# A change to a kernel

A Trainium2 kernel in raw Bass. Each change is traced through the code before it is run; then its result is given, and at the end why.

## The inputs

From the reference program:

~~~python
kernel_name = 'mk_recurrent_d2_jaxref_r8_ff32b2'
~~~

The reference program's inputs, by name, type and shape:

~~~text
L0_attn_x: float32 [2, 1024, 128]
L0_attn_q_w1: float32 [128, 512]
L0_attn_q_b1: float32 [512]
L0_attn_q_w2: float32 [512, 128]
L0_attn_q_b2: float32 [128]
L0_attn_k_w1: float32 [128, 512]
L0_attn_k_b1: float32 [512]
L0_attn_k_w2: float32 [512, 128]
L0_attn_k_b2: float32 [128]
L0_attn_v_w1: float32 [128, 512]
L0_attn_v_b1: float32 [512]
L0_attn_v_w2: float32 [512, 128]
L0_attn_v_b2: float32 [128]
L0_attn_proj_w: float32 [128, 128]
L0_attn_proj_b: float32 [128]
L0_ffn_weight: float32 [128, 128]
L0_ffn_ln_gamma: float32 [128]
L0_ffn_ln_beta: float32 [128]
L1_attn_Wq: float32 [128, 1024]
L1_attn_Wk: float32 [128, 1024]
L1_attn_Wv: float32 [128, 1024]
L1_attn_W_pre_th: float32 [16, 16]
L1_attn_W_post_th: float32 [16, 16]
L1_attn_mem_k: float32 [16, 4, 64]
L1_attn_mem_v: float32 [16, 4, 64]
L1_attn_head_scale_params: float32 [1, 16, 1, 1]
L1_attn_Wg: float32 [128, 1024]
L1_attn_bg: float32 [1024]
L1_attn_Wo: float32 [1024, 128]
L1_ffn_gate_w: float32 [8, 128]
L1_ffn_down_w: float32 [8, 64, 128]
L1_ffn_down_b: float32 [8, 64]
L1_ffn_up_w: float32 [8, 128, 64]
L1_ffn_up_b: float32 [8, 128]
~~~

## The kernel

This version passes the check below. Parts that the changes do not touch are left out, as marked.

~~~python
from contextlib import ExitStack
import concourse.bass as bass
from concourse import mybir
ALU = mybir.AluOpType
ACT = mybir.ActivationFunctionType
F32 = mybir.dt.float32
BF16 = mybir.dt.bfloat16
I32 = mybir.dt.int32
AX_X = mybir.AxisListType.X
RMAX = bass.bass_isa.ReduceOp.max
RADD = bass.bass_isa.ReduceOp.add
P = 128
# ... lines 13 to 15 left out
def program(nc, A, out, debug=None):
    B, N, D = A["L0_attn_x"].shape
    HID = A["L0_attn_q_w1"].shape[1]
    HT = HID // P
    H = A["L1_attn_W_pre_th"].shape[0]
# ... lines 21 to 28 left out
    IL = P // H
    SPLITS = 3
    KR = SPLITS * SPLITS * DH0
    KW = MEM + N
    TOPK = 64
    with ExitStack() as top:
        def sb(name, shape, dt=F32, ctx=top, side="left"):
            return ctx.enter_context(nc.sbuf_tensor(name, shape, dt, side=side))
        def ps(name, shape, ctx, dt=F32):
            return ctx.enter_context(nc.psum_tensor(name, shape, dt))
        def sem(name, ctx=top):
# ... lines 40 to 44 left out
        ones1 = sb("ones1", [P, P])
        slide = sb("slide", [P, 2 * DH1 - IL])
        kron_pre = sb("kron_pre", [P, H, IL])
        kron_post = sb("kron_post", [P, H, IL])
        ranks1 = sb("ranks1", [P, 24])
        identb = sb("identb", [P, P], BF16)
        hide = sb("hide", [P, 3 * IL], BF16)
# ... lines 52 to 55 left out
        with ExitStack() as ctx:
# ... lines 57 to 109 left out
            def _(sp):
# ... lines 111 to 115 left out
                with nc.allow_non_contiguous_dma("2048 single weights, once"):
                    for i in range(IL):
                        for w, t in (("L1_attn_W_pre_th", wpre), ("L1_attn_W_post_th", wpost)):
                            sp.dma_start(t[i:P:IL, :], A[w].rearrange("h g -> g h")).then_inc(w_in, 16)
# ... lines 120 to 131 left out
            def _(pool):
# ... lines 133 to 136 left out
                nc.gpsimd.iota(icol[:], [[1, 2 * DH1 - IL]], base=IL - DH1, channel_multiplier=0).then_inc(consts, 1)
                nc.gpsimd.iota(irow[:], [[1, IL]], base=0, channel_multiplier=0).then_inc(consts, 1)
                nc.gpsimd.memset(ones1[:], 1.0).then_inc(consts, 1)
# ... lines 140 to 144 left out
            def _(act):
# ... lines 146 to 150 left out
                for q in range(T // 4):
                    act.wait_ge(turned, q + 1)
                    nc.scalar.copy(xnT_all[:, q * 512:(q + 1) * 512], ps_t[:, q, :]).then_inc(xnT_done, 1)
                act.wait_ge(xn2_ready, 1)
                nc.scalar.activation(scratch[:], xq[:], ACT.Abs).then_inc(abs_ready, 1)
                for q in range(T // 4):
                    act.wait_ge(turned, T // 4 + q + 1)
                    nc.scalar.copy(xqT[:, q * 512:(q + 1) * 512], ps_t[:, q, :]).then_inc(xqT_done, 1)
# ... lines 159 to 164 left out
            def _(dve):
# ... lines 166 to 223 left out
                nc.vector.tensor_tensor(xq[:], xq[:], lnb[:].unsqueeze(1).to_broadcast([P, T, D]),
                                        ALU.add).then_inc(xn2_ready, 1)
# ... lines 226 to 263 left out
        def at_least(eng, s, value):
            if not isinstance(value, int) or value > 0:
                eng.wait_ge(s, value)
        def fresh(ctx, *names, also=()):
            sems = [sem(n, ctx) for n in names]
            with nc.Block() as reset:
                @reset.gpsimd
                def _(pool):
                    for s in list(also) + sems:
                        pool.sem_clear(s)
            return sems
        with nc.Fori(0, B) as batch, ExitStack() as per_batch:
# ... lines 276 to 279 left out
            with ExitStack() as layer0:
# ... lines 281 to 284 left out
                with ExitStack() as ctx:
# ... lines 286 to 306 left out
                    with nc.Block() as block:
# ... lines 308 to 399 left out
                        def _(dve):
# ... lines 401 to 405 left out
                            for s, (m, c) in enumerate(STEPS):
# ... lines 407 to 418 left out
                                else:
                                    nc.vector.tensor_tensor(
                                        va[:, 4 * c:4 * c + 4, :, 0:DH0], o.rearrange("p (t h d) -> p t h d", t=4, d=DH0),
                                        b2v[:].rearrange("p (h d) -> p h d", d=DH0).unsqueeze(1)
                                        .to_broadcast([P, 4, H, DH0]), ALU.add).then_inc(out_read, 1)
                with ExitStack() as ctx:
# ... lines 425 to 442 left out
                    with nc.Block() as block:
# ... lines 444 to 541 left out
                        def _(act):
# ... lines 543 to 550 left out
                            def copy_sums(u):
                                act.wait_ge(pv_ready, u * 2 + 2)
                                nc.scalar.copy(ot_sb[:], ot[:]).then_inc(ot_copied, 1)
# ... lines 554 to 621 left out
            with ExitStack() as ctx:
# ... lines 623 to 627 left out
                pb = sb("pb", [P, D], ctx=ctx)
# ... lines 629 to 648 left out
                pa = ps("pa1", [P, 2, 512], ctx)
# ... lines 650 to 659 left out
                with nc.Block() as block:
# ... lines 661 to 736 left out
                    def _(act):
                        for q in range(2):
                            act.wait_ge(turned, q + 1)
                            nc.scalar.copy(aoT[:, q * 512:(q + 1) * 512], pa[:, q, :]).then_inc(copied, 1)
                        for q, dst in enumerate((dwT, uwT)):
                            act.wait_ge(turned, q + 3)
                            nc.scalar.copy(dst[:], pa[:, q, :]).then_inc(copied, 1)
                        act.wait_ge(std_in, 1)
                        nc.scalar.activation(std[:], mv[:, :, 1], ACT.Sqrt).then_inc(std_out, 1)
                        for q in range(2):
                            act.wait_ge(turned, q + 5)
                            nc.scalar.copy(xnT[:, MEM + q * 512:MEM + (q + 1) * 512], pa[:, q, :]).then_inc(copied, 1)
# ... lines 749 to 849 left out
            with ExitStack() as ctx:
# ... lines 851 to 881 left out
                with nc.Block() as block:
# ... lines 883 to 967 left out
                    def _(act):
# ... lines 969 to 976 left out
                        for h in range(HALVES + LATE):
                            for m in range(4):
                                u = 4 * h + m
                                if u < U:
# ... lines 981 to 985 left out
                                    nc.scalar.copy(place(u), shaped(u, pq[:, u % 2, :])).then_inc(copied, 1)
# ... lines 987 to 1044 left out
            def before(f, s):
                return sum(UT * f(g) for g in range(s))
            n_pieces = [len(pieces(s)) for s in range(G)]
            n_copies = [len(copies_of(s)) for s in range(G)]
            again_row = sb("again_row", [P, 2], ctx=per_batch)
            again_any = sb("again_any", [P, 1], ctx=per_batch)
            again_int = sb("again_int", [P, 1], I32, ctx=per_batch)
            PR = N // (2 * IL)
            PS = PR // G
            GR = 4 * IL
            GROUPS = N // GR
            AHEAD = 3
            SOUGHT = range(12, PR)
# ... lines 1058 to 1066 left out
            def wide(p):
                return MEM + 2 * IL * (p + 1)
            def cuts(w):
                k = -(-w // 512)
                at = [w * i // k for i in range(k + 1)]
                return list(zip(at[:-1], at[1:]))
            def lean(w):
                return 1.1 * (0.30 + 0.10 * max(0.0, min(1.0, (KW - w) / 850.0)) ** 1.5)
            def on_vector(p, k):
                return k == 1
            def sought(p):
                return 2 * (p - SOUGHT[0])
            def keys_of(g):
# ... lines 1080 to 1087 stand in the diff
                g = AHEAD + i // 2
                return [(g, i % 2, k) for k in range(len(keys_of(g)))] if i >= 0 and g < GROUPS else []
            with ExitStack() as ctx:
                aT = sb("aT", [P, VB, UT, P], ctx=ctx)
                qg = sb("qg", [P, 2, PAIRS, GR], ctx=ctx)
                dstage = sb("dstage", [P, 2, 2, 512], ctx=ctx)
                dots = sb("dots", [P, 3, KW], ctx=ctx)
                xs = sb("xs", [P, 4, 2, KW], ctx=ctx)
# ... lines 1096 to 1100 left out
                sample = sb("sample", [P, 4, 2, 8], ctx=ctx)
                rm = sb("rm", [P, 4, 3, 2], ctx=ctx)
# ... lines 1103 to 1112 left out
                last = sb("last", [P, PR, 2], ctx=ctx)
                left = sb("left", [P, PR, 2], ctx=ctx)
                kept = sb("kept", [P, PR, 2], ctx=ctx)
                lowest = sb("lowest", [P, PR, 2], ctx=ctx)
                outside = sb("outside", [P, 2], ctx=ctx)
# ... lines 1118 to 1125 stand in the diff
                 masked, p_ready, turned, at_ready, out_saved, outside_ready, outside_sum) = fresh(
                    ctx, "slot0", "slot1", "q_in0", "q_in1", "dots_in0", "dots_in1", "dots_in2", "qk_ready", "staged",
                    "mixed", "xs_ready", "sampled", "start_ready", "moved0", "moved1", "moved2", "moved3",
                    "seen0", "seen1", "seen2", "seen3",
                    "seen4", "left_ready", "pool_step", "ex_ready", "ex_zero", "dve_chain", "masked", "p_ready",
# ... lines 1131 to 1133 left out
                dots_in = (in0, in1, in2)
                moved = (moved0, moved1, moved2, moved3)
                with nc.Block() as block:
                    @block.sync
                    def _(sp):
                        def fetch(g):
                            if g >= GROUPS:
                                return
                            at_least(sp, qk_ready, tiles_to(g - 1, 0, 0) if g >= 2 else 0)
                            sp.dma_start(qg[:, g % 2], qT_dram[:, g]).then_inc(q_in[g % 2], 16)
                        def save(g, half, k):
                            n = tiles_to(g, half, k)
                            c0, c1 = keys_of(g)[k]
                            sp.wait_ge(staged, n + 1)
                            for a in range(2):
                                sp.dma_start(dots_dram[g, 8 * half + a:8 * half + 8:2, :, c0:c1],
                                             dstage[:, n % 2, a, 0:c1 - c0]).then_inc(slot_saved[n % 2], 16)
                        def read(t):
                            if t >= 2 * PR:
                                return
# ... lines 1154 to 1160 stand in the diff
                        def deliver(s):
                            sp.wait_ge(at_ready, copies_to((s + 1) * UT))
                            sp.dma_start(at_dram.rearrange("p (r n) -> p r n", n=N)
                                         [:, :, s * DH1:(s + 1) * DH1], ostage[:]).then_inc(out_saved, 16)
                        with nc.allow_non_contiguous_dma("queries of a group, rows of a unit"):
# ... lines 1166 to 1172 left out
                            for i in range(-3, PR + 1):
# ... lines 1174 to 1188 left out
                    def _(pool):
# ... lines 1190 to 1192 left out
                            ins.then_inc(pool_step, 1)
                            pool.wait_ge(pool_step, n[0])
                        def start(p):
                            if not 0 <= p < PR:
# ... lines 1197 to 1203 stand in the diff
                                ins = nc.gpsimd.tensor_scalar(slope[:, q], slope[:, q],
                                                              -lean(wide(p)) * BEND1 / (TARGET * TARGET) * GROW, None,
                                                              ALU.mult)
                            ins.then_inc(start_ready, 1)
                            pool.wait_ge(start_ready, p + 1)
                        def grow(q, k):
                            new, old = off[:, q, k % 2], off[:, q, (k + 1) % 2]
                            link(nc.gpsimd.tensor_tensor(tmp[:, 1], new, old, ALU.mult))
                            link(nc.gpsimd.tensor_scalar(tmp[:, 1], tmp[:, 1], 0.0, SHORTER / GROW, ALU.is_gt, ALU.add))
                            link(nc.gpsimd.tensor_tensor(slope[:, q], slope[:, q], tmp[:, 1], ALU.mult))
                        def shift(p, k, by, base):
                            q = p % 4
                            link(nc.gpsimd.tensor_tensor(tmp[:, 2], by, slope[:, q], ALU.mult))
                            nc.gpsimd.tensor_tensor(bound[:, q], base, tmp[:, 2], ALU.add).then_inc(moved[k], 1)
                            pool.wait_ge(moved[k], p - SOUGHT[0] + 1)
                        def move0(p):
                            if p not in SOUGHT:
                                return
                            q, w = p % 4, wide(p)
                            pool.wait_ge(seen0, sought(p) + 2)
                            gap = 2 * TARGET - w
                            nc.gpsimd.tensor_scalar(tmp[:, 0], signs[:, q], gap, BEND0 / (4 * BEND1 * GROW),
                                                    ALU.add, ALU.mult)
                            link(nc.gpsimd.tensor_scalar(tmp[:, 1], signs[:, q], gap + 2 * TARGET / BEND0,
                                                         2 * FLOOR0 * TARGET / BEND0, ALU.add, ALU.max))
                            link(nc.gpsimd.tensor_tensor(off[:, q, 0], tmp[:, 0], tmp[:, 1], ALU.mult))
                            shift(p, 0, off[:, q, 0], sample[:, q, :, 7])
                        def move1(p):
# ... lines 1232 to 1235 left out
                            link(nc.gpsimd.tensor_scalar(tmp[:, 0], signs[:, q], TARGET / BEND1, FLOOR1 * TARGET / BEND1,
                                                         ALU.add, ALU.max))
# ... lines 1238 to 1240 left out
                        def move2(p):
# ... lines 1242 to 1245 left out
                            link(nc.gpsimd.tensor_scalar(off[:, q, 0], signs[:, q], 2 * TARGET - w,
                                                         0.5 * GROW * TARGET / BEND1, ALU.add, ALU.mult))
                            grow(q, 0)
                            shift(p, 2, off[:, q, 0], bound[:, q])
                        def move3(p):
                            if p not in SOUGHT:
                                return
                            q, w = p % 4, wide(p)
                            unit = LAST * GROW * TARGET / BEND1
                            pool.wait_ge(seen3, sought(p) + 2)
                            link(nc.gpsimd.tensor_scalar(off[:, q, 1], signs[:, q], 2 * TARGET - w, 0.5 * unit,
                                                         ALU.add, ALU.mult))
# ... lines 1258 to 1261 left out
                        def finish(p):
# ... lines 1263 to 1265 left out
                            link(nc.gpsimd.tensor_scalar(last[:, p, :], last[:, p, :], 2 * TOPK - wide(p) - 0.5, 0.5,
                                                         ALU.add, ALU.mult))
                            link(nc.gpsimd.tensor_scalar(left[:, p, :], last[:, p, :], ROUND, None, ALU.add))
# ... lines 1269 to 1271 left out
                        for i in range(-3, PR):
# ... lines 1273 to 1278 left out
                    @block.tensor
                    def _(pe):
                        def scores(g, half, k):
                            n = tiles_to(g, half, k)
# ... lines 1283 to 1314 stand in the diff
                                return
                            s, t = p // PS, 2 * p + j
                            at = copies_to(t)
                            if first == 0:
                                pe.wait_ge(p_ready, t + 1)
                            for n, ks in list(enumerate(copies_of(s)))[first:end]:
                                b = (at + n) % 2
                                at_least(pe, at_ready, at + n - 1)
                                for m, kb in enumerate(ks):
                                    rows = dict(key_blocks(s))[kb]
                                    mm = nc.tensor.matmul(pc[0:rows, b, m * P:(m + 1) * P],
                                                          ex[:, p % 2, j, first_of[kb]:first_of[kb] + rows], mix[:, j, :],
                                                          start=True, stop=True)
                                mm.then_inc(turned, 1)
                        def weigh(s):
# ... lines 1330 to 1332 left out
                            for r in range(PAIRS):
                                for k, rows in blocks:
                                    for half in range(2):
                                        h = 2 * r + half
                                        mm = nc.tensor.matmul(
                                            pc[half * DH1:(half + 1) * DH1, at % 2, r * DH1:(r + 1) * DH1],
                                            vn[0:rows, k, h * DH1:(h + 1) * DH1],
                                            aT[0:rows, k, :, h * IL:(h + 1) * IL],
                                            start=(k == 0), stop=(k == blocks[-1][0]))
                            mm.then_inc(turned, 1)
                        for g in range(AHEAD):
# ... lines 1344 to 1370 stand in the diff
                        def stage(g, half, k):
                            n = tiles_to(g, half, k)
                            c0, c1 = keys_of(g)[k]
# ... lines 1374 to 1380 stand in the diff
                            q, w = p % 4, wide(p)
                            if j == 0:
                                act.wait_ge(*((start_ready, p + 1) if k == 0 else (moved[k - 1], p - SOUGHT[0] + 1)))
                                if k == 3:
                                    act.wait_ge(seen0, sought(min(p + 1, PR - 1)) + 2)
                                elif k == 2:
                                    at_least(act, seen3, sought(p - 1) + 2 if p - 1 in SOUGHT else 0)
                                    act.wait_ge(seen0, sought(p) + 2)
                                else:
                                    at_least(act, seen2, sought(p - 1) + 2 if p - 1 in SOUGHT else 0)
                            else:
                                act.wait_ge((seen0, None, seen2, seen3)[k], sought(p) + 1)
                            nc.scalar.activation(junk[:, 0:w], xs[:, p % 4, j, 0:w], ACT.Sign, scale=-1.0,
                                                 bias=sample[:, q, j, 7:8] if k == 0 else bound[:, q, j:j + 1],
                                                 accum_out=signs[:, q, j:j + 1]
                                                 ).then_inc((seen0, None, seen2, seen3)[k], 1)
                        def count4(p, j):
                            if p not in SOUGHT:
                                return
                            w = wide(p)
                            act.wait_ge(moved[3], p - SOUGHT[0] + 1)
                            at_least(act, masked, sought(p - 1) + j + 1 if p - 1 in SOUGHT else 0)
                            nc.scalar.activation(below[:, j, 0:w], xs[:, p % 4, j, 0:w], ACT.Sign, scale=-1.0,
                                                 bias=bound[:, p % 4, j:j + 1], accum_out=last[:, p, j:j + 1]
                                                 ).then_inc(seen4, 1)
                        def exps(p, j):
                            if not 0 <= p < PR:
                                return
                            w, t = wide(p), 2 * p + j
# ... lines 1410 to 1414 left out
                            nc.scalar.activation(ex[:, p % 2, j, 0:w], xs[:, p % 4, j, 0:w], ACT.Exp,
                                                 bias=nmax[:, p % 4, j:j + 1]).then_inc(ex_ready, 1)
                        def back(p, j, first, end):
                            if p < 0:
                                return
                            t = 2 * p + j
                            at = copies_to(t)
                            for n, ks in list(enumerate(copies_of(p // PS)))[first:end]:
                                b = (at + n) % 2
                                rows = dict(key_blocks(p // PS))[ks[0]]
                                act.wait_ge(turned, at + n + 1)
                                nc.scalar.copy(aT[0:rows, ks[0]:ks[-1] + 1, t % UT, :],
                                               pc[0:rows, b, 0:len(ks) * P].rearrange("p (k c) -> p k c", c=P)
                                               ).then_inc(at_ready, 1)
# ... lines 1429 to 1438 left out
                        for i in range(-3, PR + 1):
                            tiles = tiles_at(i)
                            count(i + 1, 3, 0)
                            if i > 1 and i % PS == 1:
                                count(i + 1, 3, 1)
                                gather(i // PS - 1)
                                back(i - 1, 0, 0, 1)
                            else:
                                back(i - 1, 0, 0, 1)
                                count(i + 1, 3, 1)
                            back(i - 1, 0, 1, 2)
# ... lines 1450 to 1452 left out
                            back(i - 1, 0, 2, 4)
                            count(i + 2, 2, 1)
                            back(i - 1, 1, 0, 1)
                            count4(i + 1, 0)
                            back(i - 1, 1, 1, 2)
                            count4(i + 1, 1)
                            back(i - 1, 1, 2, 4)
# ... lines 1460 to 1467 left out
                    def _(dve):
                        n = [0]
                        def do(ins):
                            n[0] += 1
# ... lines 1472 to 1498 stand in the diff
                        def count(p):
                            if p not in SOUGHT:
                                return
                            w = wide(p)
                            dve.wait_ge(moved[0], p - SOUGHT[0] + 1)
                            done()
                            for j in range(2):
                                nc.vector.tensor_scalar(wk[:, j, 0:w], xs[:, p % 4, j, 0:w], bound[:, p % 4, j:j + 1],
                                                        TARGET - w, ALU.is_lt, ALU.add,
                                                        accum_out=signs[:, p % 4, j:j + 1]).then_inc(seen1, 1)
# ... lines 1509 to 1511 left out
                        def rounds(src, count):
                            for r in range(count):
                                for j in range(2):
                                    done(1)
                                    do(nc.vector.max(top[:, j, r, :], src[j] if r == 0 else wk[:, j, 0:src[j].shape[1]]))
                                if r < count - 1:
                                    for j in range(2):
                                        done(1)
                                        to = wk[:, j, 0:src[j].shape[1]]
                                        do(nc.vector.match_replace(to, top[:, j, r, :], src[j] if r == 0 else to, -BIG))
                        def mask(p):
                            w = wide(p)
                            dve.wait_ge(seen4, sought(p) + 2)
                            done()
                            for j in range(2):
                                counted(p + 2, j)
                                nc.vector.scalar_tensor_tensor(wk[:, j, 0:w], below[:, j, 0:w], BIG, xs[:, p % 4, j, 0:w],
                                                               ALU.mult, ALU.min).then_inc(masked, 1)
                        def sift(p):
                            w = wide(p)
# ... lines 1532 to 1535 left out
                        def choose(p):
                            for r in range(PICK1 // 8):
                                for j in range(2):
                                    done(1 if r else 0)
                                    src = seg[:, j].rearrange("p s e -> p (s e)") if r == 0 else seg2[:, j]
                                    do(nc.vector.max(top[:, j, r, :], src))
                                if r == 0:
                                    do(nc.vector.tensor_reduce(lowest[:, p, :], seg[:, :, :, 7], AX_X, ALU.max))
                                if r < PICK1 // 8 - 1:
                                    for j in range(2):
                                        done(1)
                                        src = seg[:, j].rearrange("p s e -> p (s e)") if r == 0 else seg2[:, j]
                                        do(nc.vector.match_replace(seg2[:, j], top[:, j, r, :], src, -BIG))
                            dve.wait_ge(left_ready, p - SOUGHT[0] + 1)
                            for j in range(2):
                                done(1)
                                do(nc.vector.scalar_tensor_tensor(
                                    picked[:, j, :], ranks1[:], left[:, p, j:j + 1],
                                    top[:, j].rearrange("p r e -> p (r e)")[:, 0:PICK1], ALU.is_equal, ALU.mult,
                                    accum_out=kept[:, p, j:j + 1]))
                        def keep(p, limit):
                            w = wide(p)
                            for j in range(2):
                                dve.wait_ge(ex_ready, 2 * p + j + 1)
                                done(1)
                                do(nc.vector.scalar_tensor_tensor(ex[:, p % 2, j, 0:w], xs[:, p % 4, j, 0:w], limit[j],
                                                                  ex[:, p % 2, j, 0:w], ALU.is_ge, ALU.mult,
                                                                  accum_out=sc[:, j:j + 1]))
                            done()
                            do(nc.vector.reciprocal(rec[:], sc[:]))
                            done()
                            for j in range(2):
                                t = 2 * p + j
                                if p > 0:
                                    dve.wait_ge(turned, copies_to(t - 2) + n_copies[(p - 1) // PS])
# ... lines 1571 to 1579 stand in the diff
                                choose(i)
                                keep(i, [kept[:, i, j:j + 1] for j in range(2)])
                                continue
                            if i >= 0:
                                if wide(i) >= TOPK:
# ... lines 1585 to 1587 left out
                                    rounds([xs[:, i % 4, j, 0:wide(i)] for j in range(2)], TOPK // 8)
                                keep(i, [top[:, j, 7, 7:8] if wide(i) >= TOPK else -BIG for j in range(2)])
                        first = SOUGHT[0]
                        many = 2 * len(SOUGHT)
                        done()
                        hits = xs[:].rearrange("p a b c -> p (a b c)")[:, 0:many * PICK1]
                        do(nc.vector.tensor_tensor(hits.rearrange("p (u e) -> p u e", e=PICK1),
                                                   left[:, first:PR, :].rearrange("p a b -> p (a b)").unsqueeze(2)
                                                   .to_broadcast([P, many, PICK1]),
                                                   ranks1[:].unsqueeze(1).to_broadcast([P, many, PICK1]), ALU.is_equal))
                        do(nc.vector.tensor_tensor(lowest[:, first:PR, :], lowest[:, first:PR, :], kept[:, first:PR, :],
                                                   ALU.is_gt))
                        do(nc.vector.tensor_tensor(last[:, first:PR, :], last[:, first:PR, :], left[:, first:PR, :],
                                                   ALU.is_gt))
                        done()
                        do(nc.vector.scalar_tensor_tensor(last[:, first:PR, :], kept[:, first:PR, :], 0.0,
                                                          last[:, first:PR, :], ALU.is_le, ALU.mult))
                        done()
                        do(nc.vector.tensor_tensor(lowest[:, first:PR, :], lowest[:, first:PR, :], last[:, first:PR, :],
                                                   ALU.max))
                        done(1)
                        do(nc.vector.reduce_sum(sc[:, 0:1], hits, AX_X))
                        done(1)
                        do(nc.vector.reduce_max(sc[:, 1:2], lowest[:, first:PR, :].rearrange("p a b -> p (a b)"), AX_X))
                        done()
                        do(nc.vector.tensor_scalar(outside[:, 0:1], sc[:, 0:1], float(many), None, ALU.is_lt))
                        do(nc.vector.tensor_copy(outside[:, 1:2], sc[:, 1:2]))
# ... lines 1615 to 1621 stand in the diff
                        do(nc.vector.tensor_copy(again_int[:], again_any[:]))
                        done()
            gate_stage = ExitStack()
            wg = sb("wg", [P, HW], ctx=gate_stage)
            wo = sb("wo", [P, PAIRS, D], ctx=gate_stage)
# ... lines 1627 to 1641 left out
            with ExitStack() as ctx:
# ... lines 1643 to 1645 left out
                dots = sb("again_dots", [P, 2, 512], ctx=ctx)
                xs = sb("again_xs", [P, 2, 2, KW], ctx=ctx)
# ... lines 1648 to 1652 left out
                pa = ps("again_pa2", [P, 2, 512], ctx)
                pb = ps("again_pb2", [P, 2, 512], ctx)
                pc = ps("again_pc2", [P, 2, 512], ctx)
                po = ps("again_po2", [P, PAIRS, DH1], ctx)
# ... lines 1657 to 1661 left out
                with nc.Block() as block:
# ... lines 1663 to 1673 left out
                    def _(pool):
                        with pool.If(again > 0):
# ... lines 1676 to 1678 left out
                            def stage(s, i, j):
# ... lines 1680 to 1682 left out
                                else:
                                    at = before(lambda g: n_pieces[g], s)
                                    back = k if j == 1 else 0
# ... lines 1686 to 1710 left out
                    def _(pe):
                        with pe.If(again > 0):
                            def front(s, i, j):
# ... lines 1714 to 1717 left out
                                for n in range(k + 1):
                                    if n < k:
                                        c0, c1 = cols[n]
# ... lines 1721 to 1728 left out
                                    if n >= 1:
                                        c0, c1 = cols[n - 1]
# ... lines 1731 to 1733 left out
                                        nc.tensor.matmul(pb[:, b, 0:c1 - c0], kron_pre[:].rearrange("p h i -> p (h i)"),
                                                         dots[:, b, 0:c1 - c0], start=True, stop=True).then_inc(mixed, 1)
                            def back(s, i, j):
                                t, k = 2 * i + j, n_copies[s]
                                at = before(lambda g: n_copies[g], s) + t * k
                                pe.wait_ge(p_ready, s * UT + t + 1)
                                for n, ks in enumerate(copies_of(s)):
                                    b = (j * k + n) % 2
                                    at_least(pe, at_ready, at + n - 1)
                                    for m, kb in enumerate(ks):
                                        rows = dict(key_blocks(s))[kb]
                                        mm = nc.tensor.matmul(pc[0:rows, b, m * P:(m + 1) * P],
                                                              ex[:, j, first_of[kb]:first_of[kb] + rows], mix[:, j, :],
                                                              start=True, stop=True)
                                    mm.then_inc(turned, 1)
# ... lines 1749 to 1782 left out
                    def _(act):
                        with act.If(again > 0):
                            def front(s, i, j):
# ... lines 1786 to 1788 left out
                                for n, (c0, c1) in enumerate(pieces(s)):
# ... lines 1790 to 1792 left out
                                    nc.scalar.copy(dots[:, b, 0:c1 - c0], pa[:, b, 0:c1 - c0]).then_inc(dots_ready, 1)
                                    if n == 0:
                                        at_least(act, p_ready, (s * PQ + i - 1) * 2)
                                    act.wait_ge(mixed, at + n + 1)
# ... lines 1797 to 1800 left out
                                    nc.scalar.copy(dst, pb[:, b, 0:c1 - c0]).then_inc(xs_ready, 1)
# ... lines 1802 to 1818 left out
                            def back(s, i, j):
                                t, k = 2 * i + j, n_copies[s]
                                at = before(lambda g: n_copies[g], s) + t * k
                                const = isinstance(i, int)
                                for n, ks in enumerate(copies_of(s)):
                                    b = (j * k + n) % 2
                                    rows = dict(key_blocks(s))[ks[0]]
                                    act.wait_ge(turned, at + n + 1)
                                    if not const:
                                        act.sem_inc(gate_act, 1)
                                    at_u = t if const else bass.ds(t, 1)
                                    src = pc[0:rows, b, 0:len(ks) * P]
                                    dst = (aT[0:rows, ks[0]:ks[-1] + 1, at_u, :])
                                    nc.scalar.copy(dst, src.rearrange("p (k c) -> p k c", c=P)).then_inc(at_ready, 1)
# ... lines 1833 to 1840 left out
                            for s in range(G):
# ... lines 1842 to 1855 left out
                                nc.scalar.copy(qT[:, :, s * DH1:(s + 1) * DH1], po[:]).then_inc(av_done, 1)
                    @block.vector
                    def _(dve):
                        with dve.If(again > 0):
                            CHAIN = 2 * (1 + 8 + 7 + 2)
                            def pair(s, i, parity):
                                n = [parity * CHAIN]
                                w = width[s]
                                def do(ins):
                                    n[0] += 1
                                    return ins.then_inc(step, 1)
                                x = [xs[:, parity, j, 0:w] for j in range(2)]
                                u = [wk[:, j, 0:w] for j in range(2)]
                                for j in range(2):
                                    t = 2 * i + j
                                    dve.wait_ge(xs_ready, before(lambda g: n_pieces[g], s) + (t + 1) * n_pieces[s])
# ... lines 1872 to 1910 left out
            with ExitStack() as ctx:
# ... lines 1912 to 1915 left out
                py = ps("py", [P, 2, 512], ctx)
                with nc.Block() as block:
# ... lines 1918 to 1959 left out
                    def _(dve):
# ... lines 1961 to 1965 left out
                        for q in range(2):
# ... lines 1967 to 1972 left out
                            nc.vector.tensor_tensor(res[:, half, :], res[:, half, :], xb[:, half, :],
                                                    ALU.add).then_inc(res_ready, 1)
# ... lines 1975 to 1987 left out
~~~

## The check

Each version is built for the chip and then run in the instruction-level simulator with its race detector on. The run must end, and the outputs must be finite and agree with the reference within bounds. A version can fail by a data race, a semaphore race, a deadlock, NaN or inf, wrong values, a read of memory that it has not written, or a refusal by the build. The simulator fills memory that was never written with NaN and refuses most reads of bytes that still belong to an earlier tile.

## Change 1, to the kernel above

~~~diff
--- before.py
+++ after.py
@@ -1080,8 +1080,11 @@
                 return cuts(wide(2 * g + 1))
             def tiles_to(g, half, k):
                 return sum(2 * len(keys_of(e)) for e in range(g)) + half * len(keys_of(g)) + k
+            def lots(p):
+                c = cuts(wide(p))
+                return [c] if len(c) < 3 else [c[:1], c[1:]]
             def mixes_to(t):
-                return sum(len(cuts(wide(e // 2))) for e in range(t))
+                return sum(len(lots(e // 2)) for e in range(t))
             def copies_to(t):
                 return sum(n_copies[e // UT] for e in range(t)) + t // UT
             def tiles_at(i):
@@ -1118,8 +1121,8 @@
                 sc = sb("sc", [P, 2], ctx=ctx)
                 rec = sb("rec1", [P, 2], ctx=ctx)
                 mix = sb("mix", [P, 2, P], ctx=ctx)
-                pa = ps("pa2", [P, 2, 2, 512], ctx)
-                pb = ps("pb2", [P, 2, 512], ctx)
+                pa = ps("pa2", [P, 2, 512], ctx)
+                pb = ps("pb2", [P, 2, 2, 512], ctx)
                 pc = ps("pc2", [P, 2, 512], ctx)
                 (slot0, slot1, q_in0, q_in1, in0, in1, in2, qk_ready, staged, mixed, xs_ready, sampled, start_ready,
                  moved0, moved1, moved2, moved3, seen0, seen1, seen2, seen3, seen4, left_ready, pool_step, ex_ready, ex_zero, step,
@@ -1154,7 +1157,7 @@
                             g, u = t // 4, t % 4
                             for n in range(tiles_to(g + 1, 0, 0) - 2, tiles_to(g + 1, 0, 0)):
                                 sp.wait_ge(slot_saved[n % 2], 32 * (n // 2 + 1))
-                            at_least(sp, mixed, mixes_to(2 * ((t - 3) // 2) + 2) - 1 + (t - 3) % 2 if t >= 3 else 0)
+                            at_least(sp, mixed, mixes_to(t - 2) if t >= 3 else 0)
                             sp.dma_start(dots[:, t % 3, 0:wide(t // 2)],
                                          dots_dram[g, :, u * IL:(u + 1) * IL, 0:wide(t // 2)]
                                          ).then_inc(dots_in[t % 3], 16)
@@ -1197,7 +1200,7 @@
                                 return
                             q = p % 4
                             pool.wait_ge(sampled, p + 1)
-                            highest = rm[:, q, len(cuts(wide(p))) - 1]
+                            highest = rm[:, q, len(lots(p)) - 1]
                             ins = nc.gpsimd.tensor_scalar(nmax[:, q], highest, -1.0, None, ALU.mult)
                             if p in SOUGHT:
                                 link(nc.gpsimd.tensor_tensor(slope[:, q], highest, sample[:, q, :, 7], ALU.subtract))
@@ -1283,32 +1286,28 @@
                             c0, c1 = keys_of(g)[k]
                             if half == 0 and k == 0:
                                 pe.wait_ge(q_in[g % 2], 16 * (g // 2 + 1))
-                            at_least(pe, staged, n - 1)
+                            at_least(pe, staged, n)
                             for cg in range(4):
                                 for a in range(2):
                                     r = 4 * half + cg
-                                    mm = nc.tensor.matmul(pa[32 * cg:32 * cg + 32, n % 2, a, 0:c1 - c0],
+                                    mm = nc.tensor.matmul(pa[32 * cg:32 * cg + 32, a, 0:c1 - c0],
                                                           qg[a * DH1:(a + 1) * DH1, g % 2, r, :],
                                                           kT[a * DH1:(a + 1) * DH1, r, c0:c1], start=True, stop=True)
                             mm.then_inc(qk_ready, 1)
-                        def blend(p, some):
+                        def blend(p, j):
                             if not 0 <= p < PR:
                                 return
-                            todo = [(j, c) for c in cuts(wide(p)) for j in range(2)]
-                            for m, (j, (c0, c1)) in enumerate(todo):
-                                if m not in some:
-                                    continue
-                                t = 2 * p + j
-                                n = mixes_to(2 * p) + m
-                                if c0 == 0:
-                                    pe.wait_ge(dots_in[t % 3], 16 * (t // 3 + 1))
-                                at_least(pe, xs_ready, n - 1)
-                                end = c1 == wide(p)
-                                mm = nc.tensor.matmul(pb[:, n % 2, 0:c1 - c0], kron_pre[:].rearrange("p h i -> p (h i)"),
-                                                      dots[:, t % 3, c0:c1], start=True, stop=not end)
-                                if end:
-                                    mm = nc.tensor.matmul(pb[:, n % 2, c1 - c0 - 2 * IL:c1 - c0], identb[:],
-                                                          hide[:, (1 - j) * IL:(3 - j) * IL], start=False, stop=True)
+                            t = 2 * p + j
+                            pe.wait_ge(dots_in[t % 3], 16 * (t // 3 + 1))
+                            for e, lot in enumerate(lots(p)):
+                                at_least(pe, xs_ready, mixes_to(t - 1) if e == 0 and t >= 2 else mixes_to(t) + e if e else 0)
+                                for k, (c0, c1) in enumerate(lot):
+                                    end = c1 == wide(p)
+                                    mm = nc.tensor.matmul(pb[:, j, k, 0:c1 - c0], kron_pre[:].rearrange("p h i -> p (h i)"),
+                                                          dots[:, t % 3, c0:c1], start=True, stop=not end)
+                                    if end:
+                                        mm = nc.tensor.matmul(pb[:, j, k, c1 - c0 - 2 * IL:c1 - c0], identb[:],
+                                                              hide[:, (1 - j) * IL:(3 - j) * IL], start=False, stop=True)
                                 mm.then_inc(mixed, 1)
                         def back(p, j, first, end):
                             if p < 0:
@@ -1344,27 +1343,26 @@
                             for half in range(2):
                                 for k in range(len(keys_of(g))):
                                     scores(g, half, k)
-                        blend(0, (0, 1))
+                        for j in range(2):
+                            blend(0, j)
                         for i in range(-3, PR + 1):
                             tiles = tiles_at(i)
-                            back(i - 1, 0, 0, 1)
-                            blend(i + 3, (2, 3))
-                            back(i - 1, 0, 1, 2)
+                            back(i - 1, 0, 0, 2)
                             for tile in tiles[:1]:
                                 scores(*tile)
                             back(i - 1, 0, 2, 4)
-                            blend(i + 3, (4, 5))
                             back(i - 1, 1, 0, 1)
+                            blend(i + 4, 0)
                             for tile in tiles[1:2]:
                                 scores(*tile)
                             back(i - 1, 1, 1, 4)
                             for tile in tiles[2:]:
                                 scores(*tile)
-                            blend(i + 4, (0, 1))
+                            blend(i + 4, 1)
                             if i > 0 and i % PS == 0:
                                 weigh(i // PS - 1)
                         pe.wait_ge(outside_ready, 1)
-                        nc.tensor.matmul(pa[:, 0, 0, 0:2], ones1[:], outside[:], start=True, stop=True
+                        nc.tensor.matmul(pa[:, 0, 0:2], ones1[:], outside[:], start=True, stop=True
                                          ).then_inc(outside_sum, 1)
                     @block.scalar
                     def _(act):
@@ -1374,7 +1372,7 @@
                             act.wait_ge(qk_ready, n + 1)
                             if n >= 2:
                                 act.wait_ge(slot_saved[n % 2], 32 * (n // 2))
-                            nc.scalar.copy(dstage[:, n % 2, :, 0:c1 - c0], pa[:, n % 2, :, 0:c1 - c0]).then_inc(staged, 1)
+                            nc.scalar.copy(dstage[:, n % 2, :, 0:c1 - c0], pa[:, :, 0:c1 - c0]).then_inc(staged, 1)
                         def count(p, k, j):
                             if p not in SOUGHT:
                                 return
@@ -1472,27 +1470,26 @@
                             return ins.then_inc(step, 1)
                         def done(back=0):
                             at_least(dve, step, n[0] - back)
-                        def prepare(p, first, end):
+                        def prepare(p, j):
                             if not 0 <= p < PR:
                                 return
-                            q, w = p % 4, wide(p)
-                            at = mixes_to(2 * p) + 2 * first
-                            if first == 0:
+                            q, w, at = p % 4, wide(p), mixes_to(2 * p + j)
+                            if j == 0:
                                 done()
-                            for m, (c0, c1) in list(enumerate(cuts(w)))[first:end]:
-                                for j in range(2):
-                                    dve.wait_ge(mixed, at + 1)
-                                    if m > 0:
-                                        dve.wait_ge(xs_ready, at - 1)
-                                    nc.vector.tensor_scalar(xs[:, p % 4, j, c0:c1], pb[:, at % 2, 0:c1 - c0], 0.0,
-                                                            rm[:, q, m - 1, j:j + 1] if m > 0 else None, ALU.add, ALU.max,
-                                                            accum_out=rm[:, q, m, j:j + 1]).then_inc(xs_ready, 1)
-                                    at += 1
-                            if first < len(cuts(w)) <= end:
-                                dve.wait_ge(xs_ready, at)
+                            for e, lot in enumerate(lots(p)):
+                                c0, c1, k = lot[0][0], lot[-1][1], len(lot)
+                                dve.wait_ge(mixed, at + e + 1)
+                                if e > 0:
+                                    dve.wait_ge(xs_ready, at + e)
+                                nc.vector.tensor_scalar(xs[:, q, j, c0:c1].rearrange("p (k c) -> p k c", k=k),
+                                                        pb[:, j, 0:k, 0:(c1 - c0) // k], 0.0,
+                                                        rm[:, q, e - 1, j:j + 1] if e > 0 else None, ALU.add, ALU.max,
+                                                        accum_out=rm[:, q, e, j:j + 1]).then_inc(xs_ready, 1)
+                            if j == 1:
+                                dve.wait_ge(xs_ready, mixes_to(2 * p + 2))
                                 if p in SOUGHT:
-                                    for j in range(2):
-                                        ins = nc.vector.max(sample[:, q, j, :], xs[:, p % 4, j, 0:w:8])
+                                    for m in range(2):
+                                        ins = nc.vector.max(sample[:, q, m, :], xs[:, q, m, 0:w:8])
                                     ins.then_inc(sampled, 1)
                                 else:
                                     dve.sem_inc(sampled, 1)
@@ -1571,9 +1568,9 @@
                                 nc.vector.tensor_scalar(mix[:, j, :], kron_post[:].rearrange("p h i -> p (h i)"),
                                                         rec[:, j:j + 1], None, ALU.mult).then_inc(p_ready, 1)
                         for i in range(-3, PR):
-                            prepare(i + 3, 0, 1)
+                            prepare(i + 3, 0)
                             count(i + 2)
-                            prepare(i + 3, 1, 3)
+                            prepare(i + 3, 1)
                             if i in SOUGHT:
                                 mask(i)
                                 sift(i)
@@ -1615,7 +1612,7 @@
                         done()
                         dve.sem_inc(outside_ready, 1)
                         dve.wait_ge(outside_sum, 1)
-                        do(nc.vector.tensor_scalar(again_row[:], pa[:, 0, 0, 0:2], 0.0, None, ALU.is_gt))
+                        do(nc.vector.tensor_scalar(again_row[:], pa[:, 0, 0:2], 0.0, None, ALU.is_gt))
                         done()
                         do(nc.vector.reduce_max(again_any[:], again_row[:], AX_X))
                         done()
~~~

### Trace

1. Diff in order. `lots(p)` groups cuts; `mixes_to` counts lots. PSUM `pa` becomes [2,512], `pb` [2,2,512]. `read` gets a new `mixed` threshold. `start` indexes `rm` by `len(lots(p)) - 1`. `scores` waits for `staged` n and drops the slot index. `blend(p, j)` runs a whole tile, writing `pb[:, j, k]`. The PE loop is reordered. The final `outside` matmul uses `pa[:, 0, 0:2]`. `stage` reads `pa[:, :, ...]`. `prepare(p, j)` reads one or two banks at once. The DVE loop calls it with 0 and 1. `again_row` reads the new `pa` index.

2. Space. Before: pa 4 banks, pb 2, pc 2. After: pa 2, pb 4, pc 2. The sum stays 8 banks of 2 KiB. No SBUF tensor changes.

3. Sizes. `xnT` is filled in two pieces of 512, so N = 1024. Heads 8*half + 8 give H = 16, IL = 8 and PR = 64. wide(p) = MEM + 16(p+1). The branch `wide(i) >= TOPK` with TOPK = 64 suggests MEM below 48; MEM itself is on a left-out line.

4. Are the pieces of a lot equal, as `rearrange("p (k c) -> p k c", k=k)` needs? For two cuts, an even w gives w/2 twice. For three cuts at MEM = 16, only p = 63 qualifies: w = 1040 gives 0, 346, 693, 1040. Lot 0 is 346 columns; lot 1 is 694, pieces 347 and 347. At MEM = 32, w = 1040 and 1056 occur; 1056 gives 352 three times. A remainder of 1 modulo 3 would break it, but neither of these sizes has one. Each piece fits a 512-column bank. The hiding columns lie in the last piece, 16 wide, at c1-c0-16. Closed for those sizes.

5. Does the PE overwrite a bank of `pb` that the DVE still reads? Tile t = 2p+j uses banks (j,0) and (j,1). At e = 0, t >= 2 it waits `mixes_to(t - 1)`, which counts all lots of tiles 0 to t-2. Trips: t=0 and 1 wait for nothing and use different j; t=2 waits for 1, the read of tile 0; t=60 waits for 59. At t=126 with MEM = 16, it waits for mixes_to(125)=125, tile 124's read. Its e = 1 waits for 126+1 = 127, the read of lot 0, before bank (0,0) is rewritten. For t=127, e=0 waits for mixes_to(126) = 126. Bank collision between PE and DVE is thereby excluded.

6. Accumulation bits. Within a lot each piece has its own bank and `start=True`; the `identb` matmul follows in the last piece's bank with `start=False`. The Trainium skill's PSUM page says first_mm clears only the bank holding the output, so piece 1 does not disturb piece 0. MATMULs complete in order, so one `mixed` increment covers a lot.

7. Do DVE thresholds agree? `at = mixes_to(2 * p + j)`, wait `mixed` at+e+1. For p=0: 1 then 2. For p=63: j=0 waits 127, 128; j=1 waits 129, 130. The PE calls tiles as 0,1 before the loop, then i+4 for both j, ending at i=59 with p=63, in order. For e=1, `xs_ready` >= at+1 orders the read of `rm[..., 0]`. The final wait mixes_to(2p+2) covers both tiles before `max`. `rm` slot 0 or 1 is the one Pool reads. Resolved.

8. Is the two-bank read legal? One PSUM input, fp32, four-byte SBUF output, partition dimension first. The Trainium skill's advanced page states that several PSUM banks may be read by one instruction. The accumulator over a three-dimensional pattern should reduce all free elements; the Trainium skill says the accumulator is per partition and does not set out the dimensions. This is a remaining uncertainty.

9. Overwrite of `xs[:, q]` from p-4. `prepare(p,0)` runs after `keep(p-4)`, which waited `ex_ready`, and `done()` covers its DVE steps. `prepare(p,1)` comes later; the intervening `count(i + 2)` reads another slot, (p-1)%4. No conflict.

10. `dots` reuse: `read(t)` fills slot t%3, last used by t-3; `mixes_to(t - 2)` counts tiles up to t-3. At t=3 it waits for 1, tile 0; at t=127 it waits for mixes_to(125)=125, which includes tile 124. Exact.

11. `pa` reuse: tile n waits `staged` >= n, so the ACT read of n-1 has completed. The two row groups a still go to different banks, as these two row tiles, which write the same partitions with no wait between them, must. At the end, the last stage feeds save, `slot_saved`, `read`, `dots_in` and the PE's blend, so the outside matmul follows the last ACT read of `pa`.

12. Can the single `pa` deadlock with ACT? In an iteration with three tiles, PE runs back(0,0..2), tile 0, back(0,2..4), back(1,0..1), blend, tile 1, back(1,1..4), tile 2. Tile 1 needs stage of tile 0. If ACT staged it after back(1,2,4), that back would need the PE's later back, and a cycle would form. The stage lines are left out; three lines stand between ACT's back(0,1,2) and back(0,2,4), with room for a stage of `tiles[:1]`. Tile 2 needs stage of tile 1, which can follow ACT's last back, since the PE issues back(1,1..4) before tile 2. No printed line gives a cycle.

13. Does the earlier blend(i+4,0) starve? It needs `xs_ready` for tile 2i+7-1, made by prepare(i+3,0) at the DVE's start of iteration i, behind keep(i-1), which needs no later PE work. It needs dots of tile 2i+8. Group g=(i+4)//2 was scored at iterations 2g-6 and 2g-5, before i=2g-4. `read` waits for tile 2i+5, blended at i-2. The place of that read among SP saves of iteration i is left out; after a save of `tiles[1]` it would block, since that tile is now behind the blend. Nothing printed shows that order. blend(i+4,1) waits for prepare(i+3,0) and earlier only through mixes_to(2i+8), meaning tile 2i+7 is excluded.

14. Correction to step 13's tile indices: for t=2i+8, mixes_to(t-1) includes tile 2i+6, which is prepare(i+3,0). For t=2i+9, mixes_to(2i+8) includes tile 2i+7, which is prepare(i+3,1), after count(i+2). The earlier blend at that place also needed results of prepare(i+3), so the dependency is not new.

15. Forecast: the counts agree and each bank has a closing wait. The riskiest new access is the rewrite of `pb[:, j, 0]` by lot 1, closed by `mixes_to(t) + e`. The remaining risk is a deadlock through the unseen SP or ACT order; a pass is expected.

Verdict before the run: it passes the check (chance of passing: 77 in 100).

### Result

The version deadlocked.

~~~text
DeadlockException: Deadlock detected!
simulate(): machine quiescent with 49 timeline(s) still parked — deadlock:
  core 0 I-10718: parked on SemWait { wait: SyncWait { sync_type: semaphore, id: 206, ant_name: Some("xs_ready"), wait_mode: sem_ge_imm, wait_value: Some(127), wait_reg: None }, receive_overhead_ns: 29 }
  core 0 I-13555: parked on SemWait { wait: SyncWait { sync_type: semaphore, id: 225, ant_name: Some("turned2"), wait_mode: sem_ge_imm, wait_value: Some(327), wait_reg: None }, receive_overhead_ns: 8 }
[cut]
~~~

## Trying a fix

The wait for `xs_ready` 127 fits the PE in `blend(63, 0)`: at t = 126, e = 1 asks for `mixes_to(126) + 1` = 127, the DVE's read of lot 0. Only p = 63 can have two lots for this number. The PE issues that blend at i = 59, before `back(58, 1, 1, 4)`. The DVE reads lot 0 in `prepare(63, 0)` at i = 60, behind `keep(59)`, whose j = 1 step waits on `turned` for every copy of tile 117, which that later `back` supplies. The cycle closes. The wait for `turned2` 327 is likely ACT's `back`; `copies_of` is left out and the message is cut. The early `blend(i + 4, 0)` set it off. The PE must finish `back(i - 1, 1)` before any second lot; moving the call serves both lots without splitting `blend`.

~~~diff
--- before.py
+++ after.py
@@ -1353,5 +1353,4 @@
                             back(i - 1, 0, 2, 4)
                             back(i - 1, 1, 0, 1)
-                            blend(i + 4, 0)
                             for tile in tiles[1:2]:
                                 scores(*tile)
@@ -1359,4 +1358,5 @@
                             for tile in tiles[2:]:
                                 scores(*tile)
+                            blend(i + 4, 0)
                             blend(i + 4, 1)
                             if i > 0 and i % PS == 0:
~~~

With all of `back(58, 1)` issued first, `keep(59)` can end, `prepare(63, 0)` reads lot 0 and `xs_ready` reaches 127. For tile 127 the wait for 129 needs `count(62)` on the DVE, whose inputs do not need later PE work in the printed code. First pieces were blended at this place before the change. Bank and semaphore counts stay. Left-out SP and ACT lines, and the accumulator over two banks, remain the risks; a pass is more likely. Chance of passing: 82 in 100.

The patched version passed the check.

The run confirms that moving `blend(i + 4, 0)` ends the deadlock; the patched version was not run on a chip. It cures the fault. The run does not show that the `turned2` wait was ACT's, which was a guess at left-out lines. The move gives up the earlier place before `tiles[1:2]` and `back(i - 1, 1, 1, 4)` in each iteration, though the second lot that hung belongs to p = 63. Splitting `blend`, so that only the second lot is issued later, is another candidate by the printed waits.

## Why change 1 failed

The rule comes from the code: each engine's program waits in order, so a wait inside a merged call must not stand ahead of work that its producer still needs. Before the change, `blend(i + 3, (2, 3))` and `blend(i + 3, (4, 5))` issued the later cuts one iteration later, after all of `back(i - 2, 1)`, whose copies the DVE's `keep(i - 1)` waits for. A chip would hang too (not run): the Trainium skill's hang page lists unsatisfiable semaphore waits as a cause.

The trace in hindsight. Steps 13 and 14 failed. They tested `blend(i + 4, ...)` against the DVE only for the e = 0 wait, `mixes_to(t - 1)`, and step 14 concluded that "the dependency is not new". Step 13's last sentence, that tile 2i+7 is excluded, is also false; step 14 corrects it. Step 5 had already computed the fatal number, "126+1 = 127", but used it only to show that the bank was safe to rewrite. It never asked in which DVE iteration that increment occurs.

The printed calls settle that: `prepare(i + 3, 0)` gives p = 63 one iteration after `blend(i + 4, 0)` does, and `keep(59)`, which the DVE runs before that `prepare`, waits on `turned` for the copies of tile 117.

Step 12's "No printed line gives a cycle" considered only the `pa` side with ACT. Step 15 named the right access but called it closed. Step 4 left MEM open; the message's value fits its MEM = 16 case, in which p = 63 alone has three cuts.

To carry over. When a change merges pieces of a software-pipelined stage into one earlier call, place every inner wait, above all the one on the last trip's extra piece, behind the work that its producer still needs. Then check that the producer does not need work queued behind that wait.
